# A change to a kernel

A Trainium2 kernel in raw Bass. Each change is traced through the code before it is run; then its result is given, and at the end why.

## The inputs

From the reference program:

~~~python
kernel_name = 'mk_dlrm_tower_d1_rec_r8_702ea5'
~~~

The reference program's inputs, by name, type and shape:

~~~text
r_dense_x: float32 [2048, 128]
ids: int32 [2048, 26]
tbl_0: float32 [1250, 128]
tbl_1: float32 [12500, 128]
tbl_2: float32 [1250, 128]
tbl_3: float32 [125000, 128]
tbl_4: float32 [1250, 128]
tbl_5: float32 [1250, 128]
tbl_6: float32 [1000, 128]
tbl_7: float32 [1000, 128]
tbl_8: float32 [12500, 128]
tbl_9: float32 [1000, 128]
tbl_10: float32 [1000, 128]
tbl_11: float32 [1000, 128]
tbl_12: float32 [1000, 128]
tbl_13: float32 [1250, 128]
tbl_14: float32 [12500, 128]
tbl_15: float32 [1000, 128]
tbl_16: float32 [1000, 128]
tbl_17: float32 [12500, 128]
tbl_18: float32 [12500, 128]
tbl_19: float32 [1000, 128]
tbl_20: float32 [12500, 128]
tbl_21: float32 [1250, 128]
tbl_22: float32 [1000, 128]
tbl_23: float32 [1250, 128]
tbl_24: float32 [1250, 128]
tbl_25: float32 [12500, 128]
W_top1: float32 [479, 512]
b_top1: float32 [512]
W_top2: float32 [512, 256]
b_top2: float32 [256]
W_top3: float32 [256, 1]
~~~

## The kernel

This version passes the check below.

~~~python
from contextlib import ExitStack
import concourse.bass as bass
from concourse import mybir
F32 = mybir.dt.float32
F32R = mybir.dt.float32r
I32 = mybir.dt.int32
I16 = mybir.dt.int16
ALU = mybir.AluOpType
ACT = mybir.ActivationFunctionType
B, D, F = 2048, 128, 26
NF = F + 1
H1, H2 = 512, 256
P = 128
TILE = P
STEP = 2 * TILE
TILES, STEPS = B // TILE, B // STEP
N1, N2 = H1 // P, H2 // P
OH_FIELDS = (6, 7, 9, 10, 11, 12, 15, 16, 19, 22)
OH_ROWS = 1000
NOH = len(OH_FIELDS)
KT = 8
OH_P = OH_ROWS // KT
UNIT = 2
UNITS = NOH // UNIT
FILLS = KT
BUFS = 12
ACT_STEPS, ACT_FILLS = 3, 2
DVE_FILLS = FILLS - ACT_FILLS
RUNS, RUN, PITCH = 3, 171, 172
FILL = RUNS * RUN
assert UNIT * STEP <= FILL and RUN < PITCH
GATHERED = tuple(f for f in range(F) if f not in OH_FIELDS)
NG = len(GATHERED)
NV = NG + 1
SLOT_OF = (F,) + GATHERED + OH_FIELDS
QF = 4
NQ = NG // QF
assert NOH % UNIT == 0 and OH_P * KT == OH_ROWS and OH_P <= P and NG % QF == 0
PIECES = ((0, OH_P // 16 * 16), (OH_P // 16 * 16, OH_P))
FIRST_UNITS = 4
FIRST_NQ = NQ + 1
RING = 8
assert UNIT * (UNITS - FIRST_UNITS) <= QF
FIRST_ORDER = ((0, 0), (1, 0), (0, 1), (0, 2), (1, 1), (0, 3), (1, 2), (1, 3), (1, 4))
FIRST_PLACES = (3, 4, 5, 0, 1, 2, 3, 4, 5)
AHEAD = 4
S4, SM, HALF_P = 4, 2, 64
GROUPS = TILE // S4
BANKG = 8
GBANKS = GROUPS // BANKG
GCOLS = SM * NF
DQ, DB = 4, 3
LAST_D = DQ * DB + 1
LAST_N = NF // DB
KZ = DQ * NF + LAST_N
ROW_J = NF + LAST_D
Z_DMAS = DQ + DB
WRAP = NF - LAST_D
TURN_DMAS = 2 * S4
HALVES = 2
HG, HT = GROUPS // HALVES, TILE // HALVES
assert NF * (NF - 1) // 2 == NF * LAST_D and LAST_N * DB == NF and KZ <= P
def quads_of(tile):
    quads = [(1 + QF * k, QF) for k in range(NQ)]
    if tile < 2:
        quads.append((NV + UNIT * FIRST_UNITS, UNIT * (UNITS - FIRST_UNITS)))
    elif tile == TILES - 1:
        quads[-1:] = [(NG - QF + 1, QF - 1), (NG, 1)]
    return quads
def quad_at(tile, k):
    return sum(len(quads_of(b)) for b in range(tile)) + k
def quad_slot(tile, k):
    return quads_of(tile)[k][0]
def quad_width(tile, k):
    return quads_of(tile)[k][1]
def act_makes(t, h):
    return t < ACT_STEPS and h >= DVE_FILLS
def tower_kernel(nc, x, ids_g, ids_oh, gathered, oh_tables, w1_pairs, w1_dense, w2, w3, b1, b2, out):
    ctx = ExitStack()
    with ctx:
        sb = lambda name, shape, dt=F32: ctx.enter_context(nc.sbuf_tensor(name, shape, dt))
        ps = lambda name, shape: ctx.enter_context(nc.psum_tensor(name, shape, F32))
        sem = lambda name: ctx.enter_context(nc.semaphore(name))
        ident = sb("ident", [P, P])
        row_i = sb("row_i", [P, KT], I32)
        row_of = sb("row_of", [P, KT])
        row_act = sb("row_act", [P, KT])
        tab = sb("tab", [P, NOH, 2, KT, D], F32R)
        NSTAGE = 6
        with nc.sbuf_tensor("stage", [P, NSTAGE, KT * D], F32) as stage:
            pass
        w1_sb = sb("w1_sb", [P, DB + 1, H1])
        w2_sb = sb("w2_sb", [P, N1, H2])
        z = [sb(f"z{e}", [P, 2, S4, DB, GROUPS]) for e in range(2)]
        h1 = sb("h1", [P, N1, STEP])
        h2 = sb("h2", [P, N2, STEP])
        w3_sb = sb("w3_sb", [P, N2])
        b1_sb = sb("b1_sb", [P, N1])
        b2_sb = sb("b2_sb", [P, N2])
        idx = sb("idx", [P, quad_at(TILES, 0), QF], I32)
        xs = [sb(f"xs{e}", [P, STEP]) for e in range(2)]
        rows = [sb(f"rows{r}", [P, QF, D]) for r in range(RING)]
        ids_b = sb("ids_b", [P, UNITS + 1, RUNS, PITCH], I16)
        onehot = [sb(f"onehot{r}", [P, FILL + 1], F32R) for r in range(BUFS)]
        emb = [sb(f"emb{e}", [P, STEP, NF]) for e in range(2)]
        gram = sb("gram", [P, SM, NF, GROUPS])
        y_sb = sb("y_sb", [HALF_P + 1, TILE])
        turn = [nc.dram_tensor(f"turn{u}", (S4 * NF, ROW_J * GROUPS), F32) for u in range(2)]
        ps_t = [ps(f"ps_t{i}", [P, QF, TILE]) for i in range(2)]
        ps_g = [ps(f"ps_g{i}", [P, 512]) for i in range(2)]
        ps_o = [ps(f"ps_o{i}", [P, UNIT, STEP]) for i in range(2)]
        ps_l = [ps(f"ps_l{i}", [P, 2, STEP]) for i in range(2)]
        consts_made = sem("consts_made")
        row_made = sem("row_made")
        row_act_made = sem("row_act_made")
        small_in = sem("small_in")
        idx_in = [sem(f"idx_in{i}") for i in range(2)]
        ids_in = [sem(f"ids_in{i}") for i in range(UNITS + 1)]
        x_in = [sem(f"x_in{u}") for u in range(2)]
        x_kept = sem("x_kept")
        rows_in = [sem(f"rows_in{r}") for r in range(RING)]
        chunk_in = [sem(f"chunk_in{r}") for r in range(NSTAGE)]
        chunk_h = sem("chunk_h")
        chunk_l = sem("chunk_l")
        gram_zeroed = sem("gram_zeroed")
        onehot_made = sem("onehot_made")
        distance_made = sem("distance_made")
        onehot_act = sem("onehot_act")
        onehot_used = sem("onehot_used")
        unit_kept = sem("unit_kept")
        quad_turned = sem("quad_turned")
        quad_kept = sem("quad_kept")
        gram_done = sem("gram_done")
        gram_kept = [sem(f"gram_kept{h}") for h in range(2)]
        turn_out = [sem(f"turn_out{u}") for u in range(2)]
        z_in = [sem(f"z_in{u}") for u in range(2)]
        half_out = [sem(f"half_out{a}") for a in range(HALVES)]
        half_in = [sem(f"half_in{a}") for a in range(HALVES)]
        weights_in = sem("weights_in")
        w1_done = sem("w1_done")
        w1_tail = sem("w1_tail")
        h1_made = sem("h1_made")
        w2_done = sem("w2_done")
        h2_made = sem("h2_made")
        w3_done = sem("w3_done")
        y_made = sem("y_made")
        y_out = sem("y_out")
        block = ctx.enter_context(nc.Block())
        f32 = lambda ap: ap.bitcast(F32)
        def chunk_count(n):
            return 16 * len(PIECES) * (n // NSTAGE + 1)
        def parts_of(n):
            return stage[0:OH_P, n % NSTAGE, :], [tab[0:OH_P, n, part].rearrange("p k d -> p (k d)") for part in range(2)]
        def rows_loaded(tile, k):
            m = quad_at(tile, k)
            return 16 * sum(quad_width(b, c) for b in range(tile + 1) for c in range(len(quads_of(b)))
                            if quad_at(b, c) <= m and quad_at(b, c) % RING == m % RING)
        def unit_at(t, o):
            return FIRST_ORDER.index((t, o)) if t < 2 else len(FIRST_ORDER) + UNITS * (t - 2) + o
        def units_to(t):
            return 1 + max(unit_at(t, o) for s, o in FIRST_ORDER if s == t) if t < 2 else unit_at(t + 1, 0)
        def fill_at(t, o, h):
            return unit_at(t, o) * FILLS + h
        def made_by_act(t, o, h):
            return ACT_FILLS * unit_at(t, o) + h - DVE_FILLS + 1
        def made_by_dve(t, o, h):
            shared = min(unit_at(t, o), unit_at(ACT_STEPS, 0))
            return DVE_FILLS * shared + FILLS * (unit_at(t, o) - shared) + h + 1
        def last_made(t):
            return (DVE_FILLS if t < ACT_STEPS else FILLS) - 1
        def ids_at(t, o):
            return FIRST_PLACES[unit_at(t, o)] if t < 2 else o
        def ids_before(t, o):
            places = [(s, b) for s, b in FIRST_ORDER if ids_at(s, b) == ids_at(t, o) and unit_at(s, b) < unit_at(t, o)]
            return (t - 1, o) if t > 2 else places[-1] if places else None
        def ids_loaded(t, o):
            before = ids_before(t, o)
            return 16 + (ids_loaded(*before) if before else 0)
        def by_vector(e, a, b, c0, c1):
            return emb[e][:, c0:c1, a:b]
        def x_of(t):
            return emb[t % 2][:].rearrange("p (u g s) f -> p u s g f", u=2, s=S4)[:, :, :, :, 0]
        def strip_at(s):
            return HALF_P * (s // SM) + NF * (s % SM), s % SM
        def strip_out(u, s):
            p, c = strip_at(s)
            to = turn[u].ap().rearrange("(s i) n -> s i n", s=S4)
            own = gram[p:p + NF, c].rearrange("p j g -> p (j g)")
            wrap = gram[p + WRAP:p + NF, c].rearrange("p j g -> p (j g)")
            return [(own, to[s, :, 0:NF * GROUPS]), (wrap[:, 0:LAST_D * GROUPS], to[s, WRAP:, NF * GROUPS:])]
        def z_back(tile):
            row = ROW_J * GROUPS
            u, e = tile % 2, tile // 2 % 2
            to = z[e][:, u].rearrange("p s d g -> p s (d g)")
            return [(bass.AP(turn[u], (DB * q + 1) * GROUPS, [[row + GROUPS, NF], [NF * row, S4], [1, DB * GROUPS]]),
                     to[NF * q:NF * (q + 1), :, :]) for q in range(DQ)] + [
                    (bass.AP(turn[u], LAST_D * GROUPS + LAST_N * blk * (row + GROUPS),
                             [[row + GROUPS, LAST_N], [NF * row, S4], [1, GROUPS]]),
                     z[e][DQ * NF:KZ, u, :, blk, :]) for blk in range(DB)]
        def half_out_to(a, s):
            p, c = strip_at(s)
            size = NF * HG
            row = ROW_J * HG
            at = (a * S4 + s) * NF * row
            flat = gram[0:P].rearrange("p s j g -> p (s j g)")[:, (SM * a + c) * size:(SM * a + c + 1) * size]
            return [(flat[p:p + NF, :], bass.AP(turn[1], at, [[row, NF], [1, size]])),
                    (flat[p + WRAP:p + NF, 0:LAST_D * HG], bass.AP(turn[1], at + WRAP * row + size, [[row, LAST_D], [1, LAST_D * HG]]))]
        def z_half(a):
            size = S4 * DB * HG
            return z[(STEPS - 1) % 2][:, 1].rearrange("p s d g -> p (s d g)")[:, size * a:size * (a + 1)]
        def half_back(a):
            row = ROW_J * HG
            at = a * S4 * NF * row
            to = z_half(a).rearrange("p (s n) -> p s n", s=S4)
            blocks = z_half(a).rearrange("p (s d g) -> p s d g", s=S4, d=DB)
            return [(bass.AP(turn[1], at + (DB * q + 1) * HG, [[row + HG, NF], [NF * row, S4], [1, DB * HG]]),
                     to[NF * q:NF * (q + 1), :, :]) for q in range(DQ)] + [
                    (bass.AP(turn[1], at + LAST_D * HG + LAST_N * blk * (row + HG), [[row + HG, LAST_N], [NF * row, S4], [1, HG]]),
                     blocks[DQ * NF:KZ, :, blk, :]) for blk in range(DB)]
        def tail_cols(part):
            return slice(0, TILE) if part == 0 else slice(TILE + HT * (part - 1), TILE + HT * part)
        def tail_chunk(part, n):
            if part == 0:
                return ps_o[0][:].rearrange("p a b -> p (a b)")[:, TILE * n:TILE * (n + 1)]
            if part == 1:
                return (ps_o[1], ps_t[0])[n // 2][:, n % 2, 0:HT]
            return ps_g[n // 2][:, HT * (n % 2):HT * (n % 2 + 1)]
        def tail_h2(part, n):
            return ps_t[1][:, n, 0:HT] if part == 2 else ps_l[0][:, n, tail_cols(part)]
        def tail_y(part):
            return HALF_P * (part > 0), slice(0, TILE) if part == 0 else slice(HT * (part - 1), HT * part)
        def gram_of(tile, h):
            if tile < TILES - 1:
                return gram[0:P].rearrange("p s j g -> p (s j) g")[:, :, BANKG * h:BANKG * (h + 1)]
            a, k = h * BANKG // HG, h % (HG // BANKG)
            return gram[0:P].rearrange("p s j g -> p (s j g)").rearrange("p (a n g) -> p a n g", a=HALVES, g=HG)[
                :, a, :, BANKG * k:BANKG * (k + 1)]
        def products_of(h):
            return ps_g[h % 2][0:P, 0:BANKG * GCOLS].rearrange("p (g c) -> p c g", c=GCOLS)
        @block.gpsimd
        def _(pool):
            nc.gpsimd.memset(ident[:], 0.0).then_inc(consts_made, 1)
            nc.gpsimd.iota(row_i[:], pattern=[[1, KT]], base=0, channel_multiplier=KT).then_inc(consts_made, 1)
            pool.wait_ge(consts_made, 2)
            nc.gpsimd.affine_select(out=ident[:], in_=ident[:], compare_op=ALU.not_equal, fill=1.0, base=0,
                                    pattern=[[-1, P]], channel_multiplier=1).then_inc(consts_made, 1)
            def gather(tile, k):
                m = quad_at(tile, k)
                if m >= RING:
                    pool.wait_ge(quad_turned, m - RING + 1)
                for i in range(quad_width(tile, k)):
                    f = SLOT_OF[quad_slot(tile, k) + i]
                    nc.gpsimd.indirect_dma_start(
                        out=rows[m % RING][:, i, :], out_offset=None,
                        in_=gathered[GATHERED.index(f)] if f in GATHERED else oh_tables[OH_FIELDS.index(f)],
                        in_offset=bass.IndirectOffsetOnAxis(ap=idx[:, m, i:i + 1], axis=0),
                    ).then_inc(rows_in[m % RING], 16)
            for tile in range(TILES):
                if tile < 2:
                    pool.wait_ge(idx_in[tile], 16)
                for k in range(len(quads_of(tile))):
                    gather(tile, k)
        @block.sync
        def _(sp):
            def load_x(t):
                if t >= 2:
                    sp.wait_ge(w1_done, 2 * (t - 1))
                sp.dma_start(xs[t % 2][:], x[t]).then_inc(x_in[t % 2], 16)
            def load_ids(t, o):
                before = ids_before(t, o)
                if before:
                    sp.wait_ge(onehot_made, made_by_dve(*before, last_made(before[0])))
                    if act_makes(before[0], FILLS - 1):
                        sp.wait_ge(onehot_act, made_by_act(*before, FILLS - 1))
                i = ids_at(t, o)
                sp.dma_start(ids_b[:, i], ids_oh[t, o].partition_broadcast(P)).then_inc(ids_in[i], 16)
            def load_chunk(n):
                if n >= AHEAD:
                    sp.wait_ge(chunk_l, n - AHEAD + 1)
                rows_of = oh_tables[n].rearrange("(p k) d -> p (k d)", k=KT)
                for a, b in PIECES:
                    sp.dma_start(stage[a:b, n % NSTAGE, :], rows_of[a:b, :]).then_inc(chunk_in[n % NSTAGE], 16)
            def load_weights():
                sp.dma_start(w1_sb[0:KZ, 0:DB, :], w1_pairs).then_inc(weights_in, 16)
                sp.dma_start(w1_sb[:, DB, :], w1_dense).then_inc(weights_in, 16)
                sp.dma_start(w2_sb[:], w2).then_inc(weights_in, 16)
            def spread(tile):
                u = tile % 2
                for h in range(2):
                    sp.wait_ge(gram_kept[h], GBANKS // 2 * (tile + 1))
                if tile >= 2:
                    sp.wait_ge(z_in[u], Z_DMAS * 16 * (tile // 2))
                for s in range(S4):
                    for src, to in strip_out(u, s):
                        sp.dma_start(to, src).then_inc(turn_out[u], 16)
            def fetch_z(tile):
                u = tile % 2
                t = tile // 2
                if t >= 2:
                    sp.wait_ge(w1_done, 2 * (t - 1))
                sp.wait_ge(turn_out[u], TURN_DMAS * 16 * (tile // 2 + 1))
                for src, to in z_back(tile):
                    sp.dma_start(to, src).then_inc(z_in[u], 16)
            def store_y(t):
                sp.wait_ge(y_made, t + 1)
                for u in range(2):
                    sp.dma_start(out.rearrange("b o -> o b")[:, STEP * t + TILE * u:STEP * t + TILE * (u + 1)],
                                 y_sb[HALF_P * u:HALF_P * u + 1, :]).then_inc(y_out, 16)
            def spread_half(a):
                for h in range(2):
                    sp.wait_ge(gram_kept[h], GBANKS // 2 * (TILES - 1) + a + 1)
                sp.wait_ge(z_in[1], Z_DMAS * 16 * (STEPS - 1))
                for s in range(S4 // 2):
                    for src, to in half_out_to(a, s):
                        sp.dma_start(to, src).then_inc(half_out[a], 16)
            def fetch_half(a):
                sp.wait_ge(w1_done, 2 * (STEPS - 2))
                sp.wait_ge(half_out[a], TURN_DMAS * 16)
                for src, to in half_back(a)[:DQ]:
                    sp.dma_start(to, src).then_inc(half_in[a], 16)
            def store_tail(part):
                sp.wait_ge(y_made, STEPS + part)
                p, cols = tail_y(part)
                to = tail_cols(part)
                a = STEP * (STEPS - 1)
                sp.dma_start(out.rearrange("b o -> o b")[:, a + to.start:a + to.stop], y_sb[p:p + 1, cols]).then_inc(y_out, 16)
            sp.dma_start(idx[:, 0:FIRST_NQ, :], ids_g[:, 0:FIRST_NQ, :]).then_inc(idx_in[0], 16)
            for n in range(AHEAD):
                load_chunk(n)
            load_ids(*FIRST_ORDER[4])
            load_ids(*FIRST_ORDER[5])
            load_chunk(4)
            sp.dma_start(idx[:, FIRST_NQ:, :], ids_g[:, FIRST_NQ:, :]).then_inc(idx_in[1], 16)
            load_x(0)
            load_chunk(5)
            load_chunk(6)
            load_ids(*FIRST_ORDER[6])
            load_chunk(7)
            load_ids(*FIRST_ORDER[7])
            load_chunk(8)
            load_ids(*FIRST_ORDER[8])
            load_chunk(9)
            for dst, src in ((b1_sb, b1), (b2_sb, b2), (w3_sb, w3)):
                sp.dma_start(dst[:], src).then_inc(small_in, 16)
            load_x(1)
            load_ids(2, 0)
            spread(0)
            load_ids(2, 1)
            load_ids(2, 2)
            sp.wait_ge(chunk_l, NOH)
            fetch_z(0)
            load_weights()
            load_ids(2, 3)
            load_ids(2, 4)
            for t in range(1, STEPS):
                spread(2 * t - 1)
                fetch_z(2 * t - 1)
                if t == STEPS - 1:
                    store_y(t - 2)
                if t + 2 < STEPS:
                    load_ids(t + 2, 0)
                    load_ids(t + 2, 1)
                    load_ids(t + 2, 2)
                spread(2 * t)
                fetch_z(2 * t)
                if t + 1 < STEPS:
                    load_x(t + 1)
                if t + 2 < STEPS:
                    load_ids(t + 2, 3)
                    load_ids(t + 2, 4)
                if t + 2 < STEPS:
                    store_y(t - 1)
            spread_half(0)
            spread_half(1)
            fetch_half(0)
            store_y(STEPS - 2)
            fetch_half(1)
            for part in range(1 + HALVES):
                store_tail(part)
            sp.wait_ge(y_out, 32 * (STEPS - 1) + 16 * (1 + HALVES))
        @block.scalar
        def _(act):
            def chunk(n):
                act.wait_ge(chunk_in[n % NSTAGE], chunk_count(n))
                at, (hi, _) = parts_of(n)
                nc.scalar.copy(hi, at).then_inc(chunk_h, 1)
            def make(t, o):
                act.wait_ge(ids_in[ids_at(t, o)], ids_loaded(t, o))
                for h in range(DVE_FILLS, FILLS):
                    n = fill_at(t, o, h)
                    if n >= BUFS:
                        act.wait_ge(onehot_used, n - BUFS + 1)
                    nc.scalar.activation(onehot[n % BUFS][0:OH_P, 0:FILL].rearrange("p (a b) -> p a b", a=RUNS),
                                         ids_b[0:OH_P, ids_at(t, o), :, 0:RUN], ACT.Abs, bias=row_act[0:OH_P, h:h + 1], scale=-1.0
                                         ).then_inc(distance_made, 1)
                for h in range(DVE_FILLS, FILLS):
                    to = onehot[fill_at(t, o, h) % BUFS][0:OH_P, 0:FILL]
                    act.wait_ge(distance_made, made_by_act(t, o, h))
                    nc.scalar.activation(to, f32(to), ACT.Relu, bias=1.0, scale=-1.0).then_inc(onehot_act, 1)
            def keep_unit(t, o):
                n = unit_at(t, o)
                act.wait_ge(onehot_used, fill_at(t, o, FILLS - 1) + 1)
                a = NV + UNIT * o
                nc.scalar.copy(by_vector(t % 2, a, a + UNIT, 0, STEP), ps_o[n % 2][:].rearrange("p f b -> p b f")).then_inc(unit_kept, 1)
            def keep_quad(tile, k):
                m = quad_at(tile, k)
                a, b = quad_slot(tile, k), quad_slot(tile, k) + quad_width(tile, k)
                cols = TILE * (tile % 2)
                act.wait_ge(quad_turned, m + 1)
                nc.scalar.copy(by_vector(tile // 2 % 2, a, b, cols, cols + TILE), ps_t[m % 2][:, 0:b - a, :].rearrange("p f b -> p b f")
                               ).then_inc(quad_kept, 1)
            def keep_bank(tile, h):
                if tile and h == 1:
                    act.wait_ge(turn_out[(tile - 1) % 2], TURN_DMAS * 16 * ((tile + 1) // 2))
                act.wait_ge(gram_done, GBANKS * tile + h + 1)
                nc.scalar.copy(gram_of(tile, h), products_of(h)).then_inc(gram_kept[h % 2], 1)
            def keep_gram(tile):
                for h in range(1, GBANKS, 2):
                    keep_bank(tile, h)
            def spread_half(a):
                for h in range(2):
                    act.wait_ge(gram_kept[h], GBANKS // 2 * (TILES - 1) + a + 1)
                act.wait_ge(z_in[1], Z_DMAS * 16 * (STEPS - 1))
                for s in range(S4 // 2, S4):
                    for src, to in half_out_to(a, s):
                        act.dma_start(to, src).then_inc(half_out[a], 16)
            def fetch_half(a):
                act.wait_ge(half_out[a], TURN_DMAS * 16)
                for src, to in half_back(a)[DQ:]:
                    act.dma_start(to, src).then_inc(half_in[a], 16)
            def layer1(t, bank):
                act.wait_ge(w1_done, 2 * t + bank + 1)
                for i in range(2):
                    n = 2 * bank + i
                    nc.scalar.activation(h1[:, n, :], ps_l[bank][:, i, :], ACT.Relu, bias=b1_sb[:, n:n + 1]
                                         ).then_inc(h1_made, 1)
            def layer2(t):
                act.wait_ge(w2_done, t + 1)
                if t:
                    act.wait_ge(w3_done, t)
                for n in range(N2):
                    last = nc.scalar.activation(h2[:, n, :], ps_l[0][:, n, :], ACT.Relu, bias=b2_sb[:, n:n + 1])
                last.then_inc(h2_made, 1)
            def tail_layer1(part):
                for half in range(2):
                    act.wait_ge(w1_tail, 2 * part + (half if part else 1) + 1)
                    for n in range(2 * half, 2 * half + 2):
                        nc.scalar.activation(h1[:, n, tail_cols(part)], tail_chunk(part, n), ACT.Relu,
                                             bias=b1_sb[:, n:n + 1]).then_inc(h1_made, 1)
            def tail_layer2(part):
                act.wait_ge(w2_done, STEPS + part)
                act.wait_ge(w3_done, STEPS - 1)
                for n in range(N2):
                    last = nc.scalar.activation(h2[:, n, tail_cols(part)], tail_h2(part, n), ACT.Relu, bias=b2_sb[:, n:n + 1])
                last.then_inc(h2_made, 1)
            def keep_x(t):
                act.wait_ge(x_in[t % 2], 16 * (t // 2 + 1))
                nc.scalar.copy(x_of(t), xs[t % 2][:].rearrange("p (u s g) -> p u s g", s=S4, g=GROUPS)).then_inc(x_kept, 1)
            for t, o in FIRST_ORDER[:4]:
                act.dma_start(ids_b[:, ids_at(t, o)], ids_oh[t, o].partition_broadcast(P)).then_inc(ids_in[ids_at(t, o)], 16)
            act.wait_ge(consts_made, 2)
            nc.scalar.activation(row_act[:], row_i[:], ACT.Abs).then_inc(row_act_made, 1)
            act.wait_ge(row_act_made, 1)
            make(0, 0)
            chunk(0)
            chunk(1)
            chunk(2)
            make(1, 0)
            chunk(3)
            keep_unit(0, 0)
            keep_quad(0, 0)
            chunk(4)
            make(0, 1)
            keep_unit(1, 0)
            keep_quad(0, 1)
            chunk(5)
            make(0, 2)
            keep_x(0)
            keep_unit(0, 1)
            keep_quad(0, 2)
            chunk(6)
            make(1, 1)
            keep_unit(0, 2)
            keep_quad(0, 3)
            chunk(7)
            make(0, 3)
            keep_unit(1, 1)
            make(1, 2)
            keep_unit(0, 3)
            keep_quad(0, 4)
            chunk(8)
            keep_quad(1, 0)
            make(1, 3)
            keep_unit(1, 2)
            keep_gram(0)
            chunk(9)
            keep_quad(1, 1)
            make(1, 4)
            keep_unit(1, 3)
            keep_quad(1, 2)
            make(2, 0)
            keep_unit(1, 4)
            keep_quad(1, 3)
            keep_quad(1, 4)
            keep_gram(1)
            act.wait_ge(small_in, 48)
            for t in range(1, STEPS - 1):
                a, b = 2 * t, 2 * t + 1
                shared = t + 1 < ACT_STEPS
                keep_x(t)
                keep_quad(a, 0)
                if shared:
                    make(t + 1, 1)
                keep_unit(t + 1, 0)
                keep_quad(a, 1)
                if shared:
                    make(t + 1, 2)
                keep_unit(t + 1, 1)
                keep_quad(a, 2)
                if shared:
                    make(t + 1, 3)
                keep_unit(t + 1, 2)
                keep_quad(a, 3)
                layer1(t - 1, 0)
                layer1(t - 1, 1)
                keep_gram(a)
                keep_quad(b, 0)
                if shared:
                    make(t + 1, 4)
                keep_unit(t + 1, 3)
                keep_quad(b, 1)
                keep_quad(b, 2)
                layer2(t - 1)
                keep_quad(b, 3)
                if t < STEPS - 2:
                    keep_unit(t + 1, 4)
                    keep_gram(b)
                else:
                    keep_gram(b)
                    keep_unit(t + 1, 4)
            t, a, b = STEPS - 1, TILES - 2, TILES - 1
            keep_x(t)
            for k in range(NQ):
                keep_quad(a, k)
            keep_gram(a)
            layer1(t - 1, 0)
            layer1(t - 1, 1)
            keep_quad(b, 0)
            keep_quad(b, 1)
            layer2(t - 1)
            keep_quad(b, 2)
            keep_quad(b, 3)
            keep_quad(b, 4)
            keep_bank(b, 1)
            spread_half(0)
            keep_bank(b, 3)
            spread_half(1)
            fetch_half(0)
            tail_layer1(0)
            fetch_half(1)
            tail_layer2(0)
            tail_layer1(1)
            tail_layer1(2)
            tail_layer2(1)
            tail_layer2(2)
        @block.vector
        def _(dve):
            def chunk(n):
                dve.wait_ge(chunk_h, n + 1)
                at, (hi, lo) = parts_of(n)
                nc.vector.tensor_tensor(lo, at, f32(hi), ALU.subtract).then_inc(chunk_l, 1)
            def make(t, o, h):
                n = fill_at(t, o, h)
                if act_makes(t, h):
                    return
                if h == 0:
                    dve.wait_ge(ids_in[ids_at(t, o)], ids_loaded(t, o))
                if n >= BUFS:
                    dve.wait_ge(onehot_used, n - BUFS + 1)
                nc.vector.tensor_scalar(onehot[n % BUFS][0:OH_P, 0:FILL].rearrange("p (a b) -> p a b", a=RUNS),
                                        ids_b[0:OH_P, ids_at(t, o), :, 0:RUN], row_of[0:OH_P, h:h + 1], None, ALU.is_equal
                                        ).then_inc(onehot_made, 1)
            def makes(t, first, end):
                if t < STEPS:
                    for n in range(first, end):
                        make(t, n // FILLS, n % FILLS)
            def makes_of(n, first, end):
                t, o = FIRST_ORDER[n]
                makes(t, FILLS * o + first, FILLS * o + end)
            def keep_bank(tile, h):
                if tile and h == 0:
                    dve.wait_ge(turn_out[(tile - 1) % 2], TURN_DMAS * 16 * ((tile + 1) // 2))
                dve.wait_ge(gram_done, GBANKS * tile + h + 1)
                nc.vector.tensor_copy(gram_of(tile, h), products_of(h)).then_inc(gram_kept[h % 2], 1)
            def keep_gram(tile):
                for h in range(0, GBANKS, 2):
                    keep_bank(tile, h)
            def keep_y(t):
                dve.wait_ge(w3_done, t + 1)
                if t:
                    dve.wait_ge(y_out, 32 * t)
                for u in range(2):
                    last = by_item(u)
                last.then_inc(y_made, 1)
            def by_item(u):
                p = HALF_P * u
                return nc.vector.tensor_copy(y_sb[p:p + 1, :].rearrange("p (g s) -> p s g", s=S4),
                                             ps_l[1][p:p + 1, 0, 0:TILE].rearrange("p (s g) -> p s g", s=S4))
            def keep_tail(part):
                dve.wait_ge(w3_done, STEPS + part)
                if part == 0:
                    dve.wait_ge(y_out, 32 * (STEPS - 1))
                p, cols = tail_y(part)
                nc.vector.tensor_copy(y_sb[p:p + 1, cols].rearrange("p (g s) -> p s g", s=S4),
                                      ps_l[1][p:p + 1, 0, cols].rearrange("p (s g) -> p s g", s=S4)).then_inc(y_made, 1)
            dve.wait_ge(consts_made, 2)
            nc.vector.tensor_copy(row_of[:], row_i[:]).then_inc(row_made, 1)
            for i in range(2):
                nc.vector.memset(ps_g[i][:], 0.0).then_inc(gram_zeroed, 1)
            dve.wait_ge(row_made, 1)
            ALL = UNITS * FILLS
            makes_of(0, 0, DVE_FILLS)
            chunk(0)
            makes_of(1, 0, 2)
            chunk(1)
            makes_of(1, 2, 4)
            chunk(2)
            makes_of(1, 4, DVE_FILLS)
            chunk(3)
            makes_of(2, 0, DVE_FILLS)
            chunk(4)
            makes_of(3, 0, 3)
            chunk(5)
            makes_of(3, 3, DVE_FILLS)
            makes_of(4, 0, DVE_FILLS)
            chunk(6)
            makes_of(5, 0, 3)
            chunk(7)
            makes_of(5, 3, DVE_FILLS)
            makes_of(6, 0, DVE_FILLS)
            makes_of(7, 0, 2)
            keep_bank(0, 0)
            makes_of(7, 2, 4)
            keep_bank(0, 2)
            chunk(8)
            makes_of(7, 4, DVE_FILLS)
            makes_of(8, 0, 2)
            chunk(9)
            makes_of(8, 2, DVE_FILLS)
            makes(2, 0, 3)
            keep_bank(1, 0)
            makes(2, 3, 5)
            keep_bank(1, 2)
            makes(2, 5, BUFS)
            for t in range(1, STEPS - 1):
                a, b = 2 * t, 2 * t + 1
                makes(t + 1, BUFS, 4 * FILLS)
                keep_gram(a)
                makes(t + 1, 4 * FILLS, ALL)
                makes(t + 2, 0, FILLS)
                if t < STEPS - 2:
                    keep_y(t - 1)
                    keep_gram(b)
                    makes(t + 2, FILLS, BUFS)
                else:
                    keep_gram(b)
                    keep_y(t - 1)
            t, a, b = STEPS - 1, TILES - 2, TILES - 1
            keep_gram(a)
            keep_gram(b)
            keep_y(t - 1)
            for part in range(1 + HALVES):
                keep_tail(part)
        @block.tensor
        def _(pe):
            def unit(t, o):
                n = unit_at(t, o)
                if n >= 2:
                    pe.wait_ge(unit_kept, n - 1)
                if t < 2:
                    pe.wait_ge(chunk_l, UNIT * (o + 1))
                for h in range(FILLS):
                    m = fill_at(t, o, h)
                    if act_makes(t, h):
                        pe.wait_ge(onehot_act, made_by_act(t, o, h))
                    else:
                        pe.wait_ge(onehot_made, made_by_dve(t, o, h))
                    for j in range(UNIT):
                        for part in range(2):
                            last = nc.tensor.matmul(
                                ps_o[n % 2][:, j, :], tab[0:OH_P, UNIT * o + j, part, h, :],
                                onehot[m % BUFS][0:OH_P, STEP * j:STEP * (j + 1)], start=(h, j, part) == (0, 0, 0),
                                stop=(h, j, part) == (KT - 1, UNIT - 1, 1), skip_group_check=True)
                    last.then_inc(onehot_used, 1)
            def first_unit():
                for j in range(UNIT):
                    for part in range(2):
                        pe.wait_ge((chunk_h, chunk_l)[part], j + 1)
                        for h in range(FILLS):
                            if j + part == 0:
                                if act_makes(0, h):
                                    pe.wait_ge(onehot_act, made_by_act(0, 0, h))
                                else:
                                    pe.wait_ge(onehot_made, made_by_dve(0, 0, h))
                            last = nc.tensor.matmul(
                                ps_o[0][:, j, :], tab[0:OH_P, j, part, h, :], onehot[h][0:OH_P, STEP * j:STEP * (j + 1)],
                                start=(j, part, h) == (0, 0, 0), stop=(j, part, h) == (UNIT - 1, 1, FILLS - 1),
                                skip_group_check=True)
                            if (j, part) == (UNIT - 1, 1):
                                last.then_inc(onehot_used, 1)
            def quad(tile, k):
                m = quad_at(tile, k)
                if m >= 2:
                    pe.wait_ge(quad_kept, m - 1)
                pe.wait_ge(rows_in[m % RING], rows_loaded(tile, k))
                for i in range(quad_width(tile, k)):
                    last = nc.tensor.transpose(ps_t[m % 2][:, i, :], rows[m % RING][:, i, :], ident[:])
                last.then_inc(quad_turned, 1)
            def products(tile):
                t, cols = tile // 2, TILE * (tile % 2)
                pe.wait_ge(quad_kept, quad_at(tile + 1, 0))
                pe.wait_ge(unit_kept, units_to(t))
                pe.wait_ge(x_kept, t + 1)
                for h in range(GBANKS):
                    if tile or h >= 2:
                        pe.wait_ge(gram_kept[h % 2], (GBANKS * tile + h) // 2)
                    for g in range(BANKG):
                        b = cols + S4 * (BANKG * h + g)
                        for q in range(S4 // SM):
                            v = emb[t % 2][:, b + SM * q:b + SM * (q + 1), :].rearrange("p b f -> p (b f)")
                            last = nc.tensor.matmul(ps_g[h % 2][HALF_P * q:HALF_P * q + GCOLS, GCOLS * g:GCOLS * (g + 1)],
                                                    v, v, start=True, stop=True)
                    last.then_inc(gram_done, 1)
            def w1_part(n, blk):
                return w1_sb[0:P if blk == DB else KZ, blk, P * n:P * (n + 1)]
            def z_part(t, blk, a, b):
                return z[t % 2][0:KZ, a:b, :, blk, :].rearrange("p u s g -> p (u s) g")
            def layer1(t, bank):
                if bank == 0:
                    for u in range(2):
                        pe.wait_ge(z_in[u], Z_DMAS * 16 * (t + 1))
                    if t:
                        pe.wait_ge(h2_made, t)
                    else:
                        pe.wait_ge(weights_in, 48)
                elif t:
                    pe.wait_ge(y_made, t)
                for i in range(2):
                    for blk in range(DB):
                        nc.tensor.matmul(ps_l[bank][:, i, :], w1_part(2 * bank + i, blk), z_part(t, blk, 0, 2),
                                         start=blk == 0, stop=False)
                    last = nc.tensor.matmul(ps_l[bank][:, i, :], w1_part(2 * bank + i, DB), xs[t % 2][:],
                                            start=False, stop=True)
                last.then_inc(w1_done, 1)
            def tail_x(part):
                if part == 2:
                    for h in range(2):
                        pe.wait_ge(gram_kept[h], GBANKS // 2 * TILES)
                v = xs[(STEPS - 1) % 2][:, 0:TILE]
                if part:
                    v = xs[(STEPS - 1) % 2][:, TILE:].rearrange("p (s a g) -> p a s g", s=S4, a=HALVES)[:, part - 1]
                for n in range(N1):
                    nc.tensor.matmul(tail_chunk(part, n), w1_part(n, DB), v, start=n == 0 or (part > 0 and n == 2), stop=False,
                                     skip_group_check=True)
            def tail_z(part):
                if part == 0:
                    pe.wait_ge(z_in[0], Z_DMAS * 16 * STEPS)
                else:
                    pe.wait_ge(half_in[part - 1], Z_DMAS * 16)
                for n in range(N1):
                    for blk in range(DB):
                        v = z_part(STEPS - 1, blk, 0, 1)
                        if part:
                            v = z_half(part - 1).rearrange("p (s d g) -> p s d g", s=S4, d=DB)[0:KZ, :, blk, :]
                        last = nc.tensor.matmul(tail_chunk(part, n), w1_part(n, blk), v,
                                                start=False, stop=blk == DB - 1, skip_group_check=True)
                    if n % 2:
                        last.then_inc(w1_tail, 1)
            def layer2(t):
                for c in range(N1):
                    pe.wait_ge(h1_made, N1 * t + max(c + 1, 2))
                    for n in range(N2):
                        last = nc.tensor.matmul(ps_l[0][:, n, :], w2_sb[:, c, P * n:P * (n + 1)], h1[:, c, :],
                                                start=(c, n) == (0, 0), stop=(c, n) == (N1 - 1, N2 - 1),
                                                skip_group_check=True)
                last.then_inc(w2_done, 1)
            def tail_layer2(part):
                if part < 2:
                    pe.wait_ge(h2_made, STEPS - 1 + part)
                for c in range(N1):
                    pe.wait_ge(h1_made, N1 * (STEPS - 1 + part) + c + 1)
                    for n in range(N2):
                        last = nc.tensor.matmul(tail_h2(part, n), w2_sb[:, c, P * n:P * (n + 1)], h1[:, c, tail_cols(part)],
                                                start=(c, n) == (0, 0), stop=(c, n) == (N1 - 1, N2 - 1),
                                                skip_group_check=True)
                last.then_inc(w2_done, 1)
            def layer3(t):
                pe.wait_ge(h2_made, t + 1)
                for n in range(N2):
                    for u in range(2):
                        last = nc.tensor.matmul(ps_l[1][HALF_P * u:HALF_P * u + 1, 0, 0:TILE], w3_sb[:, n:n + 1],
                                                h2[:, n, TILE * u:TILE * (u + 1)], start=n == 0, stop=n == N2 - 1,
                                                skip_group_check=True)
                last.then_inc(w3_done, 1)
            def tail_layer3(part):
                pe.wait_ge(h2_made, STEPS + part)
                pe.wait_ge(y_made, STEPS - 1 + part)
                p, cols = tail_y(part)
                for n in range(N2):
                    last = nc.tensor.matmul(ps_l[1][p:p + 1, 0, cols], w3_sb[:, n:n + 1], h2[:, n, tail_cols(part)],
                                            start=n == 0, stop=n == N2 - 1, skip_group_check=True)
                last.then_inc(w3_done, 1)
            pe.wait_ge(consts_made, 3)
            pe.wait_ge(gram_zeroed, 2)
            first_unit()
            quad(0, 0)
            unit(1, 0)
            quad(0, 1)
            unit(0, 1)
            quad(0, 2)
            unit(0, 2)
            quad(0, 3)
            unit(1, 1)
            unit(0, 3)
            quad(0, 4)
            quad(1, 0)
            unit(1, 2)
            products(0)
            quad(1, 1)
            unit(1, 3)
            quad(1, 2)
            unit(1, 4)
            quad(1, 3)
            quad(1, 4)
            products(1)
            pe.wait_ge(small_in, 48)
            for t in range(1, STEPS - 1):
                a, b = 2 * t, 2 * t + 1
                quad(a, 0)
                unit(t + 1, 0)
                quad(a, 1)
                unit(t + 1, 1)
                quad(a, 2)
                unit(t + 1, 2)
                quad(a, 3)
                layer1(t - 1, 0)
                layer1(t - 1, 1)
                products(a)
                quad(b, 0)
                unit(t + 1, 3)
                quad(b, 1)
                quad(b, 2)
                layer2(t - 1)
                quad(b, 3)
                if t < STEPS - 2:
                    unit(t + 1, 4)
                    layer3(t - 1)
                    products(b)
                else:
                    products(b)
                    unit(t + 1, 4)
                    layer3(t - 1)
            t, a, b = STEPS - 1, TILES - 2, TILES - 1
            for k in range(NQ):
                quad(a, k)
            products(a)
            layer1(t - 1, 0)
            layer1(t - 1, 1)
            quad(b, 0)
            quad(b, 1)
            layer2(t - 1)
            quad(b, 2)
            tail_x(0)
            quad(b, 3)
            quad(b, 4)
            products(b)
            layer3(t - 1)
            tail_z(0)
            tail_x(1)
            tail_x(2)
            tail_layer2(0)
            tail_z(1)
            tail_layer3(0)
            tail_z(2)
            tail_layer2(1)
            tail_layer2(2)
            tail_layer3(1)
            tail_layer3(2)
def kernel(**inputs):
    import numpy as np
    import concourse.bacc as bacc
    from concourse.bass_utils import run_bass_kernel_spmd
    arrays = {name: np.ascontiguousarray(a) for name, a in inputs.items()}
    ids = arrays.pop("ids")
    assert ids.dtype == np.int32 and max(OH_ROWS, 1) < 1 << 15
    low = ids.view(np.int16).reshape(B, F, 2)[:, list(OH_FIELDS), 0]
    low = low.reshape(STEPS, STEP, NOH).transpose(0, 2, 1).reshape(STEPS, UNITS, UNIT * STEP)
    low = np.pad(low, ((0, 0), (0, 0), (0, FILL - UNIT * STEP))).reshape(STEPS, UNITS, RUNS, RUN)
    arrays["ids_oh"] = np.ascontiguousarray(np.pad(low, ((0, 0), (0, 0), (0, 0), (0, PITCH - RUN))))
    quads = [(tile, k) for tile in range(TILES) for k in range(len(quads_of(tile)))]
    arrays["ids_g"] = np.ascontiguousarray(np.stack(
        [np.pad(ids[TILE * tile:TILE * (tile + 1), list(SLOT_OF[quad_slot(tile, k):quad_slot(tile, k) + quad_width(tile, k)])],
                ((0, 0), (0, QF - quad_width(tile, k)))) for tile, k in quads], axis=1))
    x = arrays.pop("r_dense_x").reshape(STEPS, 2, GROUPS, S4, D)
    arrays["x"] = np.ascontiguousarray(x.transpose(0, 4, 1, 3, 2).reshape(STEPS, D, STEP))
    w1 = arrays.pop("W_top1")
    pairs = NF * (NF - 1) // 2
    row = np.zeros((NF, NF), np.int64)
    a, b = np.triu_indices(NF, k=1)
    row[a, b] = row[b, a] = np.arange(pairs)
    vec = np.array(SLOT_OF)
    laid = np.zeros((KZ, DB, H1), w1.dtype)
    for blk in range(DB):
        for q in range(DQ):
            i = np.arange(NF)
            laid[q * NF + i, blk] = w1[row[vec[i], vec[(i + DB * q + blk + 1) % NF]]]
        i = LAST_N * blk + np.arange(LAST_N)
        laid[DQ * NF:, blk] = w1[row[vec[i], vec[(i + LAST_D) % NF]]]
    arrays["w1_pairs"] = laid
    arrays["w1_dense"] = np.ascontiguousarray(w1[pairs:])
    arrays["w2"] = np.ascontiguousarray(arrays.pop("W_top2").reshape(N1, P, H2).transpose(1, 0, 2))
    arrays["w3"] = np.ascontiguousarray(arrays.pop("W_top3").reshape(N2, P).T)
    arrays["b1"] = np.ascontiguousarray(arrays.pop("b_top1").reshape(N1, P).T)
    arrays["b2"] = np.ascontiguousarray(arrays.pop("b_top2").reshape(N2, P).T)
    nc = bacc.Bacc("TRN2", target_bir_lowering=False, num_devices=1, dynamic_dma_scratch_size=8192)
    ap = {name: nc.dram_tensor(name, a.shape, mybir.dt.from_np(a.dtype), kind="ExternalInput").ap()
          for name, a in arrays.items()}
    out = nc.dram_tensor("y", (B, 1), F32, kind="ExternalOutput").ap()
    tower_kernel(nc, ap["x"], ap["ids_g"], ap["ids_oh"], [ap[f"tbl_{f}"] for f in GATHERED],
                 [ap[f"tbl_{f}"] for f in OH_FIELDS], ap["w1_pairs"], ap["w1_dense"],
                 ap["w2"], ap["w3"], ap["b1"], ap["b2"], out)
    return run_bass_kernel_spmd(nc, [arrays], core_ids=[0]).results[0]["y"]
~~~

## The check

Each version is built for the chip and then run in the instruction-level simulator with its race detector on. The run must end, and the outputs must be finite and agree with the reference within bounds. A version can fail by a data race, a semaphore race, a deadlock, NaN or inf, wrong values, a read of memory that it has not written, or a refusal by the build. The simulator fills memory that was never written with NaN and refuses most reads of bytes that still belong to an earlier tile. The race detector takes semaphore waits and drains, with what follows from them, as order. Queue order serves between TensorE's matmuls and transposes, except in the row-tile case below; on another engine it does not order a compute instruction's write after an earlier compute instruction's read, whatever the distance. It also counts as data races, when nothing orders them, two engines on one PSUM bank and 32-partition quadrant, reads included; two matmuls from different row tiles of one tiling mode into one bank and quadrant; and two Pool instructions in which different Q7 cores both read or both write the same 16 partitions, the cores being counted from each operand's start partition. A wait on an engine's compute instruction covers its earlier compute instructions. Most reads of SBUF or PSUM bytes last written under another tensor's name are refused, padding included.

## Change 1, to the kernel above

~~~diff
--- before.py
+++ after.py
@@ -140,6 +140,7 @@
         w1_done = sem("w1_done")
         w1_tail = sem("w1_tail")
         h1_made = sem("h1_made")
+        h1_dve = sem("h1_dve")
         w2_done = sem("w2_done")
         h2_made = sem("h2_made")
         w3_done = sem("w3_done")
@@ -327,6 +328,8 @@
             sp.dma_start(idx[:, 0:FIRST_NQ, :], ids_g[:, 0:FIRST_NQ, :]).then_inc(idx_in[0], 16)
             for n in range(AHEAD):
                 load_chunk(n)
+                if n + 1 < AHEAD:
+                    load_ids(*FIRST_ORDER[n + 1])
             load_ids(*FIRST_ORDER[4])
             load_ids(*FIRST_ORDER[5])
             load_chunk(4)
@@ -442,7 +445,7 @@
                     last = nc.scalar.activation(h2[:, n, :], ps_l[0][:, n, :], ACT.Relu, bias=b2_sb[:, n:n + 1])
                 last.then_inc(h2_made, 1)
             def tail_layer1(part):
-                for half in range(2):
+                for half in range(1 if part == HALVES else 2):
                     act.wait_ge(w1_tail, 2 * part + (half if part else 1) + 1)
                     for n in range(2 * half, 2 * half + 2):
                         nc.scalar.activation(h1[:, n, tail_cols(part)], tail_chunk(part, n), ACT.Relu,
@@ -456,8 +459,7 @@
             def keep_x(t):
                 act.wait_ge(x_in[t % 2], 16 * (t // 2 + 1))
                 nc.scalar.copy(x_of(t), xs[t % 2][:].rearrange("p (u s g) -> p u s g", s=S4, g=GROUPS)).then_inc(x_kept, 1)
-            for t, o in FIRST_ORDER[:4]:
-                act.dma_start(ids_b[:, ids_at(t, o)], ids_oh[t, o].partition_broadcast(P)).then_inc(ids_in[ids_at(t, o)], 16)
+            act.dma_start(ids_b[:, ids_at(0, 0)], ids_oh[0, 0].partition_broadcast(P)).then_inc(ids_in[ids_at(0, 0)], 16)
             act.wait_ge(consts_made, 2)
             nc.scalar.activation(row_act[:], row_i[:], ACT.Abs).then_inc(row_act_made, 1)
             act.wait_ge(row_act_made, 1)
@@ -606,6 +608,11 @@
                 p = HALF_P * u
                 return nc.vector.tensor_copy(y_sb[p:p + 1, :].rearrange("p (g s) -> p s g", s=S4),
                                              ps_l[1][p:p + 1, 0, 0:TILE].rearrange("p (s g) -> p s g", s=S4))
+            def last_layer1():
+                dve.wait_ge(w1_tail, 2 * HALVES + 2)
+                for n in range(2, N1):
+                    nc.vector.tensor_scalar(h1[:, n, tail_cols(HALVES)], tail_chunk(HALVES, n), b1_sb[:, n:n + 1], 0.0,
+                                            ALU.add, ALU.max).then_inc(h1_dve, 1)
             def keep_tail(part):
                 dve.wait_ge(w3_done, STEPS + part)
                 if part == 0:
@@ -669,8 +676,10 @@
             keep_gram(a)
             keep_gram(b)
             keep_y(t - 1)
-            for part in range(1 + HALVES):
-                keep_tail(part)
+            keep_tail(0)
+            last_layer1()
+            keep_tail(1)
+            keep_tail(2)
         @block.tensor
         def _(pe):
             def unit(t, o):
@@ -788,7 +797,12 @@
                 if part < 2:
                     pe.wait_ge(h2_made, STEPS - 1 + part)
                 for c in range(N1):
-                    pe.wait_ge(h1_made, N1 * (STEPS - 1 + part) + c + 1)
+                    if part < HALVES:
+                        pe.wait_ge(h1_made, N1 * (STEPS - 1 + part) + c + 1)
+                    elif c >= 2:
+                        pe.wait_ge(h1_dve, c - 1)
+                    else:
+                        pe.wait_ge(h1_made, N1 * (STEPS - 1 + part) + c + 1)
                     for n in range(N2):
                         last = nc.tensor.matmul(tail_h2(part, n), w2_sb[:, c, P * n:P * (n + 1)], h1[:, c, tail_cols(part)],
                                                 start=(c, n) == (0, 0), stop=(c, n) == (N1 - 1, N2 - 1),
~~~

### Trace

1. Hunks in diff order.
 - New semaphore `h1_dve`.
 - SP: `load_ids(*FIRST_ORDER[n + 1])` for n = 0..2, placed between the first `load_chunk` calls. It touches `ids_b` and `ids_in`.
 - ACT `tail_layer1`: part 2 runs only half 0. It touches `h1`, `h1_made`, `w1_tail` and `ps_g`.
 - ACT prologue: one DMA (field unit (0,0)) instead of four.
 - DVE: new `last_layer1`, which waits on `w1_tail`, reads `ps_g[1]` and `b1_sb`, writes `h1[:, 2:4, 192:256]` and increments `h1_dve`.
 - DVE tail order: `keep_tail(0)`, `last_layer1()`, `keep_tail(1)`, `keep_tail(2)`.
 - PE `tail_layer2(2)`: c = 0, 1 wait on `h1_made`, and c = 2, 3 wait on `h1_dve`.

2. Are the four first id loads still issued exactly once each? FIRST_ORDER[0..3] = (0,0), (1,0), (0,1), (0,2), and FIRST_PLACES gives places 3, 4, 5, 0. ACT now issues (0,0) to place 3. SP issues n=0: (1,0) to place 4; n=1: (0,1) to place 5; n=2: (0,2) to place 0. At n=3, `n + 1 < AHEAD` is 4 < 4, false, and FIRST_ORDER[4] is loaded on the line after the loop as before. There is one load each, none doubled.

3. Can the moved loads block SP? `ids_before` for these three looks for an earlier unit in the same place; places 4, 5 and 0 have none, so it returns None and no wait is issued. `load_chunk(0..3)` has n < AHEAD, so no wait either. SP runs straight through to `load_chunk(4)`, which waits `chunk_l` >= 1. That needs DVE chunk(0), after `makes_of(0, 0, 6)`, which needs only `ids_in[3]` >= 16 from ACT's DMA, and `chunk_h` 1 from ACT after `make(0, 0)`. No loop forms.

4. Do the `ids_in` counts stay unambiguous across two issuing queues? Place 3 gets 16 from ACT's DMA, then 16 from SP's (1,2). Before that SP waits `onehot_made` >= made_by_dve(0,0,5) = 6 and `onehot_act` >= made_by_act(0,0,7) = 2. Both follow the consumers' `ids_in[3]` >= 16 waits, so the second DMA is ordered after the first and after the reads. Place 4: (1,0) then (1,3), both from SP. The latter waits `onehot_made` >= 12 and `onehot_act` >= 4, again after the readers' waits. Place 5 and place 0 behave the same way, place 0 being refilled by (2,0). Each increment is separated from the next by a wait, so no wait can be met by mixed increments.

5. ACT's shortened tail. `tail_layer1(2)` waits `w1_tail` >= 2*2+0+1 = 5. PE increments `w1_tail` at n = 1 and n = 3 of each `tail_z`, giving 2 per part and 6 in all. Value 5 is `tail_z(2)` n = 1, so chunks 0 and 1 in `ps_g[0][:, 0:64]` and `[:, 64:128]` are finished. Meanwhile PE writes chunks 2 and 3 in `ps_g[1]`, another bank (each `ps_g` is 512 fp32, one 2 KiB bank). No conflict there. Part 0 waits on 2 for both halves, unchanged; part 1 waits on 3 and 4.

6. `h1_made` totals with STEPS = 8: `layer1` for t = 0..6 gives 28, part 0 reaches 32, part 1 reaches 36, part 2 now reaches 38. PE `tail_layer2(2)` waits 4*9+1 = 37 at c = 0 and 38 at c = 1. Both are reached. Does anything else wait for 39 or 40? `layer2` stops at t = 6, and `tail_layer2(1)` waits at most 36. Nothing hangs on the lost two.

7. DVE's new reads. `dve.wait_ge(w1_tail, 2 * HALVES + 2)` is 6, the last matmul of `tail_z(2)`. `tail_chunk(2, 2)` and `(2, 3)` are `ps_g[1][:, 0:64]` and `[:, 64:128]`, complete at 6. After it PE runs `tail_layer2(1)` into `ps_l[0]`, `tail_layer2(2)` into `ps_t[1]`, and `tail_layer3` into `ps_l[1]`. None of these touches `ps_g[1]`. ACT reads `ps_g[0]` in that window, then `ps_l[0]` and `ps_t[1]`. ACT's old reads of `ps_g[1]`, `keep_bank(b, 3)`, are covered by `tail_x(2)` waiting `gram_kept[h]` >= 2 * 16 = 32 on PE. So DVE has the bank alone.

8. `b1_sb` on DVE: who orders its load? DVE never waits `small_in`. PE does, `pe.wait_ge(small_in, 48)` after `products(1)`, and 48 is all three DMAs. The `w1_tail` increment of 6 comes from a later PE matmul, so DVE's wait inherits the order. The suspicion of a read ahead of the bias DMA ends at that PE line.

9. Is `h1[:, 2:4, 192:256]` free to overwrite? Earlier readers are PE's `layer2(6)` matmuls. They precede `tail_z(2)` on PE; the Trainium skill's TensorE page says matmuls start and complete in program order, so `w1_tail` 6 covers them. Earlier writers are ACT's `layer1(6)`, which PE awaited through `h1_made` in `layer2(6)`. Concurrent accesses use other columns: part 1 is 128:192, part 0 is 0:128; ACT's part 2 writes rows n = 0, 1. No byte overlaps.
 The aliasing with `stage`: w1_sb 8192 + w2_sb 4096 + z 6144 + h1 4096 + h2 2048 = 24576 bytes, exactly the stage size, so `h1` lies on old stage bytes. The stage users ended long before: SP waited `chunk_l` >= 10 before `fetch_z(0)`, and PE's z wait carries that on. PE reads only columns newly written as `h1`.

10. Operand legality: fp32 PSUM input [128, 64], fp32 SBUF scalar [128, 1], immediate 0.0, ops add then max, fp32 SBUF output [128, 64]. One PSUM tensor input, as the PSUM page allows for VectorE. The result max(x + b, 0) equals Relu with bias. The `h1` tensor is F32, as PE already takes it.

11. PE against `h1_dve`: c = 2 waits 1, c = 3 waits 2. DVE increments at n = 2 then n = 3, and one engine alone increments. Right row for right count.

12. Does the new DVE order deadlock? PE order: `tail_layer2(0)`, `tail_z(1)`, `tail_layer3(0)`, `tail_z(2)`, `tail_layer2(1)`, `tail_layer2(2)`, `tail_layer3(1)`, `tail_layer3(2)`. DVE `keep_tail(0)` waits `w3_done` 8, given by `tail_layer3(0)`, and `y_out` 224, from stores that SP issues after `y_made` 7. SP's `fetch_half(1)` follows `store_y(6)`, which needs only `keep_y(6)`, ahead of all this. Then `last_layer1` needs `tail_z(2)`, which needs `half_in[1]` only: SP's four DMAs and ACT's three, the latter issued after `tail_layer1(0)`. `tail_layer2(2)` then gets `h1_dve` 2, `tail_layer3(1)` gets `y_made` 8 from `keep_tail(0)` and `h2_made` 9, and `keep_tail(1)` gets `w3_done` 9. Had `last_layer1` stood after `keep_tail(1)` there would be a cycle; it does not.

13. What did ACT's dropped wait on 6 protect? ACT's next steps wait `w2_done` 9 for `ps_l[0]` and 10 for `ps_t[1]`, each from the PE matmuls that fill them. `h2` columns of parts 1 and 2 were last read by `layer3(6)`, covered by `w3_done` >= 7. Nothing leaned on the lost wait.

14. Weighing: no fault was met. The riskiest new access is DVE's read of `b1_sb`, unguarded on its own queue; `pe.wait_ge(small_in, 48)` followed by `w1_tail` closes it. Next is the read of `ps_g[1]`, closed by `w1_tail` >= 6. The forecast is that the version passes.

Verdict before the run: it passes the check (chance of passing: 94 in 100).

### Result

The version passed the check.

## Why change 1 passed

A near version failed with a data race:

~~~text
PsumBankConflict: PSUM bank conflict (core 0): Activation READ(ps_g0) and the earlier DVE READ(ps_g0) both use PSUM bank 2, partitions 0-31, and nothing orders them: the earlier instruction is DVE instruction #345 and engine Activation is only synchronized with DVE instructions through #343.
[cut]
~~~

From that version to this one (the hunks that bear on the fault; 5 others are left out):

~~~diff
--- before.py
+++ after.py
@@ -447,7 +446,7 @@
                 last.then_inc(h2_made, 1)
             def tail_layer1(part):
-                for half in range(2):
+                for half in range(1 if part == HALVES else 2):
                     act.wait_ge(w1_tail, 2 * part + (half if part else 1) + 1)
-                    for n in range(2 * half, 2 * half + (1 if part == HALVES else 2)):
+                    for n in range(2 * half, 2 * half + 2):
                         nc.scalar.activation(h1[:, n, tail_cols(part)], tail_chunk(part, n), ACT.Relu,
                                              bias=b1_sb[:, n:n + 1]).then_inc(h1_made, 1)
@@ -611,14 +610,8 @@
                                              ps_l[1][p:p + 1, 0, 0:TILE].rearrange("p (s g) -> p s g", s=S4))
             def last_layer1():
-                for half in range(2):
-                    n = 2 * half + 1
-                    dve.wait_ge(w1_tail, 2 * HALVES + half + 1)
+                dve.wait_ge(w1_tail, 2 * HALVES + 2)
+                for n in range(2, N1):
                     nc.vector.tensor_scalar(h1[:, n, tail_cols(HALVES)], tail_chunk(HALVES, n), b1_sb[:, n:n + 1], 0.0,
                                             ALU.add, ALU.max).then_inc(h1_dve, 1)
-            def last_layer2():
-                dve.wait_ge(w2_done, STEPS + HALVES)
-                n = N2 - 1
-                nc.vector.tensor_scalar(h2[:, n, tail_cols(HALVES)], tail_h2(HALVES, n), b2_sb[:, n:n + 1], 0.0,
-                                        ALU.add, ALU.max).then_inc(h2_dve, 1)
             def keep_tail(part):
                 dve.wait_ge(w3_done, STEPS + part)
~~~

The easiest place to break was the split of the last part's layer-1 chunks between ScalarE and VectorE. `tail_chunk` returns `ps_g[n // 2][:, HT * (n % 2):HT * (n % 2 + 1)]` for part 2, so chunks 0 and 1 share `ps_g[0]` and chunks 2 and 3 share `ps_g[1]`.

The rule is stated in the check and in the Trainium skill's PSUM page: two engines may not use one bank and quadrant unordered, reads included and disjoint columns too.

Here `for half in range(1 if part == HALVES else 2)` leaves ScalarE only `ps_g[0]`, and `for n in range(2, N1)` gives VectorE only `ps_g[1]`. The engines need no order between them.

The near version split each pair instead. ScalarE took n = 0 and 2, while VectorE took `n = 2 * half + 1`, that is 1 and 3. Both waited on the same `w1_tail` value, 5 for the first pair, and nothing ordered one read after the other. The message reports exactly two reads of `ps_g0`, Activation against DVE #345, with Activation synchronized only through #343. It prints no columns, so chunks 0 and 1 are the likely pair.

VectorE's bank is filled before its read by `dve.wait_ge(w1_tail, 2 * HALVES + 2)`, value 6. The simulator pass does not settle behaviour on a chip.

The trace in hindsight. The forecast was right. Step 7, with step 5, decided it: ScalarE has `ps_g[0]`, VectorE has `ps_g[1]`, and `w1_tail` 6 follows the last matmul into it. Step 14 ranked the `b1_sb` read above that bank; the near version's failure came from two engines sharing a bank, `ps_g[0]`.

One step is false. Step 3 says `makes_of(0, 0, 6)` "needs only `ids_in[3]` >= 16"; the vector stream must also pass `dve.wait_ge(consts_made, 2)` and `dve.wait_ge(row_made, 1)` first. No loop arises from them, so its finding stands.

The pass agrees with the doubts closed in steps 8, 9 and 12: the order of the bias load, the reuse of `h1`, and the deadlock question. No step rested on left-out lines.

To carry over. When work on PSUM tiles is split between ScalarE and VectorE without an order between them, map each chunk to its bank and check that no bank and quadrant goes to both engines, even when both only read disjoint columns.
